# A change to a kernel

A Trainium2 kernel in raw Bass. Each change is traced through the code before it is run; then its result is given, and at the end why.

## The inputs

From the reference program:

~~~python
kernel_name = 'mk_cond_resid_d2_seqx_r2_091e92'
~~~

The reference program's inputs, by name, type and shape:

~~~text
x: float32 [8, 512, 2048]
itok_B_4_50: int32 [8]
itok_B_0_7: int32 [8]
L0_cond_A: float32 [64, 2048, 16]
L0_cond_B: float32 [64, 16, 2048]
L1_cond_W: float32 [2048, 2048]
L1_cond_Wr: float32 [8, 2048]
L1_cond_A: float32 [8, 16, 2048]
L1_cond_B: float32 [8, 2048, 16]
~~~

## The kernel

This version passes the check below. Parts that the changes do not touch are left out, as marked.

~~~python
import concourse.bass as bass
from concourse import mybir
from contextlib import ExitStack
def adapted_moe_lora_kernel(nc, x, adapter_ids, language_ids, A0, B0, W, Wr, A, Bm, out):
    f32, f32r, i32, u32 = mybir.dt.float32, mybir.dt.float32r, mybir.dt.int32, mybir.dt.uint32
    ALU = mybir.AluOpType
    ACT = mybir.ActivationFunctionType
    P = 128
    NB, T, D = x.shape
    NAD, _, R = A0.shape
    E = Wr.shape[0]
    LANG_BIAS, SCALING = 5.0, 2.0
    KT = D // P
    TT = T // P
    ER = E * R
    NAUX = ER + E
    AW = NAUX + R
    LOW = 256
    CW = 512
    HT = T // 2
    HK = KT // 2
    HO = D // 2
    KP = HK // 2
    AG = D + NAUX
    assert NB * R == P and ER == P and KT == 16 and TT == 4 and D == 4 * CW
    NI = 7
    LORA = {1: (0, 0), 3: (1, 1), 4: (1, 2), 6: (0, 1)}
    PLAN = []
# ... lines 29 to 34 left out
    SLOT_OF = {unit: i for i, unit in enumerate(PLAN)}
    UNIT_AT = [SLOT_OF[product, 0, 0] for product in range(NI)]
    SLOTS0, SLOTS = 36, len(PLAN)
    RING, RAWS = 3, 4
    SR = 6
    t_scr = nc.dram_tensor("t_scr", (NI, 2, KP, P, 2, CW), f32, kind="Internal").ap()
    a_scr = nc.dram_tensor("a_scr", (2, P, AG), f32, kind="Internal").ap()
    b0_scr = nc.dram_tensor("b0_scr", (P, KT, 2, P), f32, kind="Internal").ap()
    bt_scr = nc.dram_tensor("bt_scr", (P, 3, HO), f32, kind="Internal").ap()
# ... lines 44 to 67 left out
    with ctx:
        def sem(name):
            return ctx.enter_context(nc.semaphore(name))
        def sb(name, shape, dt, c=ctx):
            return c.enter_context(nc.sbuf_tensor(name, shape, dt))
        ident = sb("ident", [P, P], f32)
        iota = sb("iota", [P, E], f32)
        bias = sb("bias", [P, NB, E], f32)
        awb = sb("awb", [P, KT, 2, AW], f32r)
# ... lines 77 to 91 stand in the diff
        ixf = sb("ixf", [P, TT, 2], f32)
        df = sb("df", [P, TT], f32)
        ex = sb("ex", [P, TT], f32)
        den = sb("den", [P, TT], f32)
        wt2 = sb("wt2", [P, TT, 2], f32)
# ... lines 97 to 140 stand in the diff
        def two(b, q, kp):
# ... lines 142 to 152 stand in the diff
        d_ost = [sem(f"d_ost{c}") for c in range(2)]
        d_u2 = [sem(f"d_u2{c}") for c in range(2)]
        d_u3 = [sem(f"d_u3{c}") for c in range(2)]
        c_tr, c_xc, c_xh, c_xl, c_ax = (sem(n) for n in ("c_tr", "c_xc", "c_xh", "c_xl", "c_ax"))
        c_dl, c_x1, c_h0, c_l0, c_add = (sem(n) for n in ("c_dl", "c_x1", "c_h0", "c_l0", "c_add"))
        c_sph, c_spl, c_wh, c_wl, c_used = (sem(n) for n in ("c_sph", "c_spl", "c_wh", "c_wl", "c_used"))
        c_wt, c_wc, c_id, c_t = (sem(n) for n in ("c_wt", "c_wc", "c_id", "c_t"))
        c_sum, c_eva, c_evd = (sem(n) for n in ("c_sum", "c_eva", "c_evd"))
        c_gp, c_ga, c_gd = (sem(n) for n in ("c_gp", "c_ga", "c_gd"))
        GP, GA, GD = 3, 7, 27
# ... lines 163 to 177 left out
        def wait_used(e, g):
# ... lines 179 to 181 left out
            elif b == 0:
                e.wait_ge(c_sum, 4 * (i // 9) + 4)
# ... lines 184 to 194 stand in the diff
            return 6 if n == 1 else 6 + u % 2
# ... lines 196 to 202 stand in the diff
                else:
                    e.wait_ge(c_gd, GD)
            elif u >= 2:
                e.wait_ge(c_xc, 16 * n + u - 1)
            elif n:
                if u == 0:
                    e.wait_ge(c_gd, GD * n)
                else:
                    e.wait_ge(c_x1, 16 * n)
            for k in range(2):
# ... lines 213 to 219 stand in the diff
            if kp == 0 and n >= 1:
                b = n - 1
                if n == 1:
                    e.wait_ge(c_l0, 16)
                elif q < 2:
                    if n == 2:
                        wait_used(e, SLOTS0 - 1)
# ... lines 227 to 231 left out
            e.wait_ge(c_tr, 16 * n + u + 1)
            e.copy(two(n, q, kp), pb[:, x_bank(n, u), :]).then_inc(c_xc, 1)
        def x_hi(e, n, u):
            q, kp = x_unit(u)
# ... lines 236 to 241 stand in the diff
            e.wait_ge(c_xh, 16 * n + u + 1)
            e.tensor_tensor(out=xal[:, u % 2, :, :].rearrange("p k t -> p (k t)"), in0=two(n, q, kp),
                            in1=xah[:, u % 2, :, :].rearrange("p k t -> p (k t)").bitcast(f32), op=ALU.subtract)\
             .then_inc(c_xl, 1)
        def aux_products(e, n, u):
# ... lines 247 to 265 left out
        def aux_low(e, n, half):
            e.wait_ge(c_ax, 16 * n + 8 * half + 8)
            if half == 0 and n:
                e.wait_ge(c_gp, GP * n)
            e.copy(auxl[:, 2 * half:2 * half + 2, :], pb[:, 4:6, AW:2 * AW]).then_inc(c_ga, 1)
        def aux_sum(e, n, half):
            e.wait_ge(c_ga, GA * n + half + 1)
            e.tensor_tensor(out=aux[:, 2 * half:2 * half + 2, :], in0=pb[:, 4:6, 0:AW],
                            in1=auxl[:, 2 * half:2 * half + 2, :], op=ALU.add).then_inc(c_gd, 1)
        def bx_hi(e, n):
            e.wait_ge(c_gd, GD * n + 2)
            e.copy(st48[:, :, 0:R].bitcast(f32r), aux[:, :, NAUX:AW]).then_inc(c_ga, 1)
            e.copy(st48[:, :, 2 * R:3 * R].bitcast(f32r), aux[:, :, NAUX:AW]).then_inc(c_ga, 1)
        def bx_lo(e, n):
            e.wait_ge(c_ga, GA * n + 4)
            e.tensor_tensor(out=st48[:, :, R:2 * R], in0=aux[:, :, NAUX:AW], in1=st48[:, :, 0:R], op=ALU.subtract)\
             .then_inc(c_gd, 1)
        def bx_transpose(e, n):
            e.wait_ge(c_gd, GD * n + 3)
            e.wait_ge(c_xc, 16 * n + 16)
            for t in range(TT):
                last = e.transpose(pb[:, 6, t * P:(t + 1) * P], st48[:, t, :], ident[:, :])
            last.then_inc(c_gp, 1)
        def bx_keep(e, n):
            e.wait_ge(c_gp, GP * n + 1)
            if n:
                e.wait_ge(c_dl, 16 * n)
# ... lines 293 to 299 stand in the diff
            last.then_inc(c_gp, 1)
        def aux_final(e, n):
            e.wait_ge(c_gp, GP * n + 2)
            for m in range(2):
                e.tensor_tensor(out=aux[:, 2 * m:2 * m + 2, 0:NAUX], in0=aux[:, 2 * m:2 * m + 2, 0:NAUX],
                                in1=pb[:, 4 + m, 0:2 * NAUX].rearrange("p (t n) -> p t n", t=2), op=ALU.add)\
                 .then_inc(c_gd, 1)
# ... lines 307 to 345 left out
        def hg_transpose(e, n):
            e.wait_ge(c_gd, GD * n + 26)
            e.wait_ge(c_x1, 16 * n + 16)
            for t in range(TT):
                last = e.transpose(pb[:, 6, t * P:(t + 1) * P], hg[:, t, :], ident[:, :])
            last.then_inc(c_gp, 1)
        def hg_hi(e, n):
# ... lines 353 to 374 stand in the diff
            for k in range(2):
                at = (q % 2 * HK + 2 * kp + k) * P
                last = e.matmul(pb[:, delta_bank(n, u), k * HT:(k + 1) * HT], a0g[:, at:at + P],
                                bxt[:, q // 2 * HT:(q // 2 + 1) * HT], start=True, stop=True)
            last.then_inc(c_dl, 1)
        def adapt(e, n, u):
            q, kp = delta_unit(n, u)
            e.wait_ge(c_dl, 16 * n + u + 1)
            e.tensor_tensor(out=two(n, q, kp), in0=two(n, q, kp), in1=pb[:, delta_bank(n, u), :], op=ALU.add)\
             .then_inc(c_x1, 1)
# ... lines 385 to 390 stand in the diff
            e.wait_ge(c_h0, u + 1)
            e.tensor_tensor(out=xl0[:, q, 2 * kp:2 * kp + 2, :].rearrange("p k t -> p (k t)"), in0=two(0, q, kp),
                            in1=xh0[:, q, 2 * kp:2 * kp + 2, :].rearrange("p k t -> p (k t)").bitcast(f32),
                            op=ALU.subtract).then_inc(c_l0, 1)
        def add_s1(e, b, half):
            e.wait_ge(c_x1, 16 * b + 16)
# ... lines 397 to 449 left out
        def first_load(e, g):
            c, k = divmod(g, 9)
            if g >= 2:
                if (g - 2) % 9 == 8:
# ... lines 454 to 459 stand in the diff
                     .then_inc(d_raw[g % 2], 16)
                else:
# ... lines 462 to 464 left out
        def add_identity(e, g):
# ... lines 466 to 469 left out
            for h in range(2):
                block = w_raw(g)[:, 2 * h + k % 2, h, :]
                e.tensor_tensor(out=block, in0=block, in1=ident[:, :], op=ALU.add).then_inc(c_id, 1)
        def w_transpose(e, g, h):
            c, k = divmod(g, 9)
            w = w_number(g)
            if h == 0:
                e.wait_ge(d_raw[g % 2], raw_in(g))
                if k // 2 == c:
# ... lines 479 to 484 stand in the diff
        def w_keep(e, g, h):
            w = w_number(g)
# ... lines 487 to 493 left out
        def w_sums(e, g):
# ... lines 495 to 509 left out
        def w_store(e, g):
            w = w_number(g)
            e.wait_ge(c_wc, 2 * w + 2)
            e.dma_start(w_place(g, 0, 2), w_kept(g)[:, :, 0:HT]).then_inc(d_bs[w % 2], 16)
            e.dma_start(w_place(g, 6, 1), w_kept(g)[:, 1:2, HT:CW]).then_inc(d_bs[w % 2], 16)
        def w_sums_store(e, g):
            w = w_number(g)
            e.wait_ge(c_t, 4 * w + 4)
            e.dma_start(w_place(g, 2, 4), tst[:, :, :]).then_inc(d_ts, 16)
        def pair_load(e, g):
# ... lines 520 to 529 left out
            elif s == 1:
                e.wait_ge(c_wl, SLOTS0)
            else:
                e.wait_ge(c_wl, SLOTS0 - 4 + s)
                e.wait_ge(c_t, 4 * (28 + s + 1))
# ... lines 535 to 540 stand in the diff
            e.dma_start(raw[:, s, :, :], source).then_inc(d_raw[s], 16)
        def pair_source(g):
# ... lines 543 to 549 left out
        def pair_hi(e, g):
# ... lines 551 to 561 left out
        def pair_lo(e, g):
            e.wait_ge(c_wh, g + 1)
            e.tensor_tensor(out=pair_split(wl, g), in0=pair_source(g), in1=pair_split(wh, g).bitcast(f32),
                            op=ALU.subtract).then_inc(c_wl, 1)
# ... lines 566 to 568 left out
            return e.matmul(o, l, wh[:, g % RING, k, :], start=False, stop=stop)
        def first_products(e, i, h):
# ... lines 571 to 578 stand in the diff
                toks = slice(t % 2 * P, (t % 2 + 1) * P)
                q = t // 2 * 2 + h
                last = three_products(e, pb[:, t, :], xh0[:, q, k, toks], xl0[:, q, k, toks], i, h,
                                      k == 0 and h == 0, False)
            if h == 1:
                last.then_inc(c_used, 1)
# ... lines 585 to 690 left out
        for product in range(NI):
            for c in range(2):
                SUM_AT[SLOT_OF[(product, None, None) if c == 0 and product in LORA else (product, c, KP - 1)]] = (product, c)
        SPLIT_AT = {}
        for product in range(NI):
# ... lines 696 to 745 stand in the diff
                e.wait_ge(c_ac, 4)
            if g >= 6:
                e.wait_ge(c_al, g - 5)
            for m in range(4):
                at = 4 * (g % 4) + m
                block = a0p[:, at, :, :].rearrange("p b r -> p (b r)") if g < 4 else a0t[:, at * P:(at + 1) * P]
                last = e.transpose(pb[:, g % 2, m * P:(m + 1) * P], block, ident[:, :])
            last.then_inc(c_at, 1)
        def a0_copy(e, g):
            e.wait_ge(c_at, g + 1)
            e.copy(a0t[:, :].rearrange("c (p j) -> c j p", j=KT)[:, 4 * g:4 * g + 4, :],
                   pb[:, g % 2, :].rearrange("c (j p) -> c j p", j=4)).then_inc(c_ac, 1)
        def a0_hi(e, g):
            e.wait_ge(c_at, 4 + g + 1)
            e.copy(a0h[:, 4 * g:4 * g + 4, :].rearrange("p k n -> p (k n)"), pb[:, g % 2, :]).then_inc(c_ah, 1)
        def a0_lo(e, g):
            e.wait_ge(c_ah, g + 1)
            e.tensor_tensor(out=a0l[:, 4 * g:4 * g + 4, :].rearrange("p k n -> p (k n)"), in0=pb[:, g % 2, :],
                            in1=a0h[:, 4 * g:4 * g + 4, :].rearrange("p k n -> p (k n)").bitcast(f32),
                            op=ALU.subtract).then_inc(c_al, 1)
        def a0_rows_hi(e):
            e.wait_ge(c_ac, 4)
            e.copy(arh.bitcast(f32r), a0t[:, :]).then_inc(c_ar, 1)
        def a0_rows_lo(e):
            e.wait_ge(c_ar, 1)
            e.tensor_tensor(out=arl.bitcast(f32r), in0=a0t[:, :], in1=arh, op=ALU.subtract).then_inc(c_ar, 1)
        def g_products(e):
            e.wait_ge(c_al, 4)
            for k in range(KT):
                for s, w in enumerate((a0h, a0l)):
                    last = e.matmul(pb[:, 0, 0:2 * AW], w[:, k, :], awb[:, k, :, :].rearrange("p s n -> p (s n)"),
# ... lines 777 to 784 left out
        def g_hi(e):
            e.wait_ge(c_gx, 2)
            e.copy(gs[0].bitcast(f32r), gx).then_inc(c_gh, 1)
        def g_lo(e):
            e.wait_ge(c_gh, 1)
            e.tensor_tensor(out=gs[1].bitcast(f32r), in0=gx, in1=gs[0], op=ALU.subtract).then_inc(c_gh, 1)
# ... lines 791 to 808 stand in the diff
            e.tensor_copy(lidf[:, :], lid[:, :]).then_inc(c_lang, 1)
            e.wait_ge(c_lang, 1)
            e.tensor_tensor(out=bias[:, :, :], in0=iota[:, :].unsqueeze(1).to_broadcast([P, NB, E]),
                            in1=lidf[:, :].unsqueeze(2).to_broadcast([P, NB, E]), op=ALU.is_equal).then_inc(c_lang, 1)
            e.wait_ge(c_lang, 2)
# ... lines 814 to 886 stand in the diff
            e.wait_ge(c_pool, 2)
            e.affine_select(out=ident[:, :], in_=ident[:, :], compare_op=ALU.not_equal, fill=1.0, base=0,
                            pattern=[[-1, P]], channel_multiplier=1).then_inc(c_pool, 1)
# ... lines 890 to 952 stand in the diff
                    bx_transpose(e, 1)
                if i == 28:
                    aux_adapted(e, 1)
# ... lines 956 to 958 left out
                if more:
                    w_transpose(e, i + 3, 0)
                if i % 9 == 8:
# ... lines 962 to 967 stand in the diff
                    w_transpose(e, i + 3, 1)
                if i % 9 != 8:
                    first_products(e, i, 1)
            for b in range(1, NB):
                n = b + 1
                for i in range(SLOTS):
                    if i == 2:
                        hg_transpose(e, b)
                    if n < NB:
# ... lines 977 to 984 left out
                        if 36 <= i < 52:
                            delta(e, n, i - 36)
                    if is_lora(b, i):
                        gated_products(e, b, i)
# ... lines 989 to 1021 stand in the diff
                    bx_hi(e, 1)
                if i == 27:
                    bx_keep(e, 1)
# ... lines 1025 to 1038 left out
            for b in range(1, NB):
                n = b + 1
                for i in range(SLOTS):
# ... lines 1042 to 1061 left out
                    if n < NB and i in (17, 32):
                        aux_low(e, n, (i - 17) // 15)
# ... lines 1064 to 1105 stand in the diff
                if i == 26:
                    bx_lo(e, 1)
# ... lines 1108 to 1127 left out
            for b in range(1, NB):
                n = b + 1
                for i in range(SLOTS):
# ... lines 1131 to 1163 left out
                    if n < NB and i in (17, 32):
                        aux_sum(e, n, (i - 17) // 15)
# ... lines 1166 to 1183 stand in the diff
                    adapter_rows(e, 1)
                if i in (4, 5):
                    x_load(e, 1, i - 4)
# ... lines 1187 to 1213 left out
            for c in range(2):
                e.wait_ge(d_ost[c], 128 + 32 * (NB - 1))
                e.wait_ge(d_u2[c], 16 * (NB - 1))
                e.wait_ge(d_u3[c], 16 * (NB - 1))
        with nc.Block() as block:
            @block.gpsimd
            def _(e):
                pool_start(e)
# ... lines 1222 to 1248 stand in the diff
def kernel(**inputs):
    import numpy as _np
# ... lines 1251 to 1255 left out
    for name in _INS:
        a = _np.ascontiguousarray(inputs[name])
        arrays[f"in_{name}_dram"] = a
        args.append(nc.dram_tensor(f"in_{name}_dram", a.shape, _mybir.dt.from_np(a.dtype), kind="ExternalInput").ap())
    for i, (shape, dtype) in enumerate(_OUTS):
        dt = _mybir.dt.from_np(_np.dtype(dtype))
        args.append(nc.dram_tensor(f"out_{i}_dram", shape, dt, kind="ExternalOutput").ap())
# ... lines 1263 to 1265 left out
~~~

## The check

Each version is built for the chip and then run in the instruction-level simulator with its race detector on. The run must end, and the outputs must be finite and agree with the reference within bounds. A version can fail by a data race, a semaphore race, a deadlock, NaN or inf, wrong values, a read of memory that it has not written, or a refusal by the build. The simulator fills memory that was never written with NaN and refuses most reads of bytes that still belong to an earlier tile.

## Change 1, to the kernel above

~~~diff
--- before.py
+++ after.py
@@ -77,15 +77,20 @@
         pool_a = sb("pool_a", [P, 4, HK, HT], f32)
         raw = sb("raw", [P, RAWS, 2, CW], f32)
         xst = sb("xst", [P, 2, 2, CW], f32)
+        ost = sb("ost", [P, 4, CW], f32)
+        s1 = ExitStack()
+        bt = sb("bt", [P, D], f32, s1)
+        late = sb("late", [P, HO], f32, s1)
+        s1.close()
         xah = sb("xah", [P, 2, 2, HT], f32r)
         xal = sb("xal", [P, 2, 2, HT], f32r)
+        hgh = sb("hgh", [P, T], f32r)
+        hgl = sb("hgl", [P, T], f32r)
         a0g = sb("a0g", [P, AG], f32r)
         aux = sb("aux", [P, TT, AW], f32)
         auxl = sb("auxl", [P, TT, AW], f32)
         st48 = sb("st48", [P, TT, P], f32)
         bxt = sb("bxt", [P, T], f32r)
-        hgh = sb("hgh", [P, T], f32r)
-        hgl = sb("hgl", [P, T], f32r)
         lg = sb("lg", [P, TT, E], f32)
         mx = sb("mx", [P, TT, E], f32)
         ix = sb("ix", [P, TT, E], u32)
@@ -97,44 +102,42 @@
         oh = sb("oh", [P, TT, 2, E], f32)
         ohw = sb("ohw", [P, TT, 2, E], f32)
         gate = sb("gate", [P, TT, E], f32)
-        ost = sb("ost", [P, 4, CW], f32)
         tst = sb("tst", [P, 4, HT], f32)
         hg = auxl[:, :, 0:ER]
         pb = ctx.enter_context(nc.psum_tensor("pb", [P, 8, CW], f32))
-        s1 = ExitStack()
-        a0t = sb("a0t", [P, D], f32, s1)
-        a0h = sb("a0h", [P, KT, P], f32r, s1)
-        a0l = sb("a0l", [P, KT, P], f32r, s1)
-        an = sb("an", [P, D], f32, s1)
-        wrg = sb("wrg", [P, D], f32, s1)
-        b0n = sb("b0n", [P, D], f32, s1)
-        bn = sb("bn", [P, E, KT, R], f32, s1)
-        bnj = sb("bnj", [P, KT, P], f32, s1)
-        a0n = sb("a0n", [P, NB, KT, R], f32, s1)
-        a0p = sb("a0p", [P, KT, NB, R], f32, s1)
-        bt = sb("bt", [P, D], f32, s1)
-        ids = sb("ids", [1, NB], i32, s1)
-        lid = sb("lid", [P, NB], i32, s1)
-        lidf = sb("lidf", [P, NB], f32, s1)
-        ioi = sb("ioi", [P, E], i32, s1)
-        s1.close()
+        ids = sb("ids", [1, NB], i32)
+        lid = sb("lid", [P, NB], i32)
+        lidf = sb("lidf", [P, NB], f32)
+        ioi = sb("ioi", [P, E], i32)
+        s2 = ExitStack()
+        an = sb("an", [P, D], f32, s2)
+        wrn = sb("wrn", [P, D], f32, s2)
+        b0n = sb("b0n", [P, D], f32, s2)
+        a0t = sb("a0t", [P, D], f32, s2)
+        a0h = sb("a0h", [P, KT, P], f32r, s2)
+        a0l = sb("a0l", [P, KT, P], f32r, s2)
+        a0n = sb("a0n", [P, NB, KT, R], f32, s2)
+        a0p = sb("a0p", [P, KT, NB, R], f32, s2)
+        b0h = sb("b0h", [P, KT, P], f32, s2)
+        b0l = sb("b0l", [P, KT, P], f32, s2)
+        s2.close()
         wh = sb("wh", [P, RING, 2, CW], f32r)
         wl = sb("wl", [P, RING, 2, CW], f32r)
-        s2 = ExitStack()
-        xh0 = sb("xh0", [P, 4, HK, HT], f32r, s2)
-        xl0 = sb("xl0", [P, 4, HK, HT], f32r, s2)
-        s2.close()
+        s3 = ExitStack()
+        xh0 = sb("xh0", [P, 4, HK, HT], f32r, s3)
+        xl0 = sb("xl0", [P, 4, HK, HT], f32r, s3)
+        s3.close()
         pool_b = sb("pool_b", [P, 3, HK, HT], f32)
         sh = sb("sh", [P, SR, 2, HT], f32r)
         sl = sb("sl", [P, SR, 2, HT], f32r)
         u2 = sb("u2", [P, 2, 2, CW], f32)
         u3 = sb("u3", [P, 2, 2, CW], f32)
-        b0h = ost[:, :, :].rearrange("p a n -> p (a n)").rearrange("p (k n) -> p k n", k=KT)
-        b0l = raw[:, 2:4, :, :].rearrange("p a c n -> p (a c n)").rearrange("p (k n) -> p k n", k=KT)
+        bn = ost[:, :, :].rearrange("p t n -> p (t n)").rearrange("p (e j r) -> p e j r", e=E, j=KT)
+        bnj = xst[:, :, :, :].rearrange("p a t n -> p (a t n)").rearrange("p (j n) -> p j n", j=KT)
         arh = a0n[:, :, :, :].rearrange("p b j r -> p (b j r)")
         arl = a0p[:, :, :, :].rearrange("p j b r -> p (j b r)")
-        gxl, gx = wrg[:, 0:NAUX], wrg[:, 256:256 + NAUX]
-        gs = [wrg[:, 512 + 256 * s:512 + 256 * s + NAUX] for s in range(2)]
+        gxl, gx = late[:, 0:NAUX], late[:, 256:256 + NAUX]
+        gs = [late[:, 512 + 256 * s:512 + 256 * s + NAUX] for s in range(2)]
         def quarter(b, q):
             n = BUFS[b][q]
             return pool_a[:, n, :, :] if n < 4 else pool_b[:, n - 4, :, :]
@@ -142,11 +145,14 @@
             return quarter(b, q)[:, 2 * kp:2 * kp + 2, :].rearrange("p k t -> p (k t)")
         def four(b, q, half):
             return quarter(b, q)[:, 4 * half:4 * half + 4, :].rearrange("p k t -> p (k t)")
-        c_pool, c_lang, c_xp, c_sh, c_xd, c_bb = (sem(n) for n in ("c_pool", "c_lang", "c_xp", "c_sh", "c_xd", "c_bb"))
+        c_pool, c_lang, c_ap, c_aph, c_apl, c_bp, c_bph, c_bpl, c_bb = (
+            sem(n) for n in ("c_pool", "c_lang", "c_ap", "c_aph", "c_apl", "c_bp", "c_bph", "c_bpl", "c_bb"))
         c_a0p, c_at, c_ac, c_ah, c_al, c_ar = (sem(n) for n in ("c_a0p", "c_at", "c_ac", "c_ah", "c_al", "c_ar"))
         c_gm, c_gx, c_gh, c_bnj, c_bt, c_btc = (sem(n) for n in ("c_gm", "c_gx", "c_gh", "c_bnj", "c_bt", "c_btc"))
         d_ids, d_lid, d_a, d_b0, d_a0, d_bn = (sem(n) for n in ("d_ids", "d_lid", "d_a", "d_b0", "d_a0", "d_bn"))
-        d_scr, d_ag, d_bc = sem("d_scr"), sem("d_ag"), sem("d_bc")
+        d_b0s, d_as, d_gs, d_bt, d_btd, d_ar, d_ag, d_bc = (
+            sem(n) for n in ("d_b0s", "d_as", "d_gs", "d_bt", "d_btd", "d_ar", "d_ag", "d_bc"))
+        d_x0 = [sem(f"d_x0{n}") for n in range(4)]
         d_x = [sem(f"d_x{n}") for n in range(2)]
         d_raw = [sem(f"d_raw{n}") for n in range(RAWS)]
         d_ts, d_bs = sem("d_ts"), [sem(f"d_bs{n}") for n in range(2)]
@@ -184,11 +190,19 @@
             else:
                 e.wait_ge(c_sum, sum_of(b, PLAN[i][0], PLAN[i][1]))
         x_v = x.rearrange("b (a t p) n -> b a p t n", a=2, p=P)
+        def x_place(n, m):
+            return xst[:, m % 2, :, :] if n or m % 4 < 2 else ost[:, 2 * (m % 2):2 * (m % 2) + 2, :]
         def x_load(e, n, m):
-            if n or m >= 2:
+            half, cols = m // 4, m % 4
+            if n == 0:
+                if m >= 4:
+                    e.wait_ge(c_tr, 2 * m - 6)
+            elif n == 1 and m < 2:
+                e.wait_ge(c_bt, 4)
+            else:
                 e.wait_ge(c_tr, 16 * n + 2 * m - 2)
-            half, cols = m // 4, m % 4
-            e.dma_start(xst[:, m % 2, :, :], x_v[n, half, :, :, cols * CW:(cols + 1) * CW]).then_inc(d_x[m % 2], 16)
+            e.dma_start(x_place(n, m), x_v[n, half, :, :, cols * CW:(cols + 1) * CW])\
+             .then_inc(d_x[m % 2] if n else d_x0[m % 4], 16)
         def x_unit(u):
             return u // 4, u % 4
         def x_bank(n, u):
@@ -196,7 +210,10 @@
         def x_transpose(e, n, u):
             m = u // 2
             if u % 2 == 0:
-                e.wait_ge(d_x[m % 2], 16 * (4 * n + m // 2 + 1))
+                if n:
+                    e.wait_ge(d_x[m % 2], 16 * (4 * (n - 1) + m // 2 + 1))
+                else:
+                    e.wait_ge(d_x0[m % 4], 16 * (m // 4 + 1))
             if n == 1:
                 if u:
                     e.wait_ge(c_xc, 16 + u)
@@ -213,7 +230,7 @@
                 for t in range(2):
                     at = (u % 2 * 2 + k) * P
                     last = e.transpose(pb[:, x_bank(n, u), (2 * k + t) * P:(2 * k + t + 1) * P],
-                                       xst[:, m % 2, t, at:at + P], ident[:, :])
+                                       x_place(n, m)[:, t, at:at + P], ident[:, :])
             last.then_inc(c_tr, 1)
         def x_keep(e, n, u):
             q, kp = x_unit(u)
@@ -236,6 +253,8 @@
             e.wait_ge(c_xc, 16 * n + u + 1)
             if 16 * n + u >= 2:
                 e.wait_ge(c_ax, 16 * n + u - 1)
+            if n == 1 and u == 0:
+                e.wait_ge(d_bt, 16)
             e.copy(xah[:, u % 2, :, :].rearrange("p k t -> p (k t)"), two(n, q, kp)).then_inc(c_xh, 1)
         def x_lo(e, n, u):
             q, kp = x_unit(u)
@@ -293,7 +312,10 @@
             e.copy(bxt[:, :], pb[:, 6, :]).then_inc(c_ga, 1)
         def aux_adapted(e, n):
             e.wait_ge(c_ga, GA * n + 5)
-            e.wait_ge(d_ag, 96 if n == 0 else 96 + 48 * n)
+            e.wait_ge(d_ag, 48 * n + 48)
+            if n == 0:
+                e.wait_ge(c_x1, 12)
+                e.wait_ge(c_btc, 4)
             for t in range(TT):
                 last = e.matmul(pb[:, 4 + t // 2, t % 2 * NAUX:(t % 2 + 1) * NAUX], bxt[:, t * P:(t + 1) * P],
                                 a0g[:, D:AG], start=True, stop=True)
@@ -353,22 +375,31 @@
             e.wait_ge(c_gp, GP * n + 3)
             if n:
                 wait_used(e, pair_of(n, 0) - 1)
+            else:
+                e.wait_ge(d_btd, 16)
             e.copy(hgh[:, :], pb[:, 6, :]).then_inc(c_ga, 1)
         def hg_lo(e, n):
             e.wait_ge(c_ga, GA * n + 7)
             e.tensor_tensor(out=hgl[:, :], in0=pb[:, 6, :], in1=hgh[:, :].bitcast(f32), op=ALU.subtract)\
              .then_inc(c_gd, 1)
         def delta_unit(n, u):
-            return (u % 4, u // 4) if n == 0 else (u // 4, u % 4)
+            return ((0, 2, 1, 3)[u % 4], u // 4) if n == 0 else (u // 4, u % 4)
         def delta_bank(n, u):
-            return (6, 4, 5)[u % 3] if n < 2 else x_bank(n, u)
+            if n == 0:
+                return 6 if u >= 12 or u % 2 == 0 else 4
+            return (6, 4, 5)[u % 3] if n == 1 else x_bank(n, u)
         def delta(e, n, u):
             q, kp = delta_unit(n, u)
             if u == 0:
                 e.wait_ge(c_ga, GA * n + 5)
-            elif n < 2 and u < 3:
+                if n == 0:
+                    e.wait_ge(d_ar, 48)
+            elif n == 0:
+                if u >= 2:
+                    e.wait_ge(c_x1, u if u >= 13 else u - 1)
+            elif n == 1 and u < 3:
                 e.wait_ge(c_gd, GD * n + 5)
-            elif n < 2:
+            elif n == 1:
                 e.wait_ge(c_x1, 16 * n + u - 2)
             elif u >= 2:
                 e.wait_ge(c_x1, 16 * n + u - 1)
@@ -385,6 +416,10 @@
         def first_hi(e, u):
             q, kp = delta_unit(0, u)
             e.wait_ge(c_x1, u + 1)
+            if u == 0:
+                e.wait_ge(c_gm, 1)
+                e.wait_ge(d_b0s, 32)
+                e.wait_ge(d_as, 32)
             e.copy(xh0[:, q, 2 * kp:2 * kp + 2, :].rearrange("p k t -> p (k t)"), two(0, q, kp)).then_inc(c_h0, 1)
         def first_lo(e, u):
             q, kp = delta_unit(0, u)
@@ -454,6 +489,8 @@
                     e.wait_ge(c_wl, g - 1)
                 else:
                     e.wait_ge(c_wt, 2 * w_number(g - 2) + 2)
+            if g == 8:
+                e.wait_ge(d_bt, 16)
             for w in range(2):
                 if k == 8:
                     e.dma_start(raw[:, g % 2, 0, w * HT:(w + 1) * HT], bt_scr[:, w, c * HT:(c + 1) * HT])\
@@ -479,6 +516,8 @@
                     e.wait_ge(c_id, 4 * c + 2 * (k % 2) + 2)
             if w or h:
                 e.wait_ge(c_wc, 2 * w + h)
+            else:
+                e.wait_ge(c_xc, 16)
             for j in range(4):
                 last = e.transpose(pb[:, 7, j * P:(j + 1) * P], w_raw(g)[:, j, h, :], ident[:, :])
             last.then_inc(c_wt, 1)
@@ -535,6 +574,8 @@
                 e.wait_ge(d_bs[s - 2], 32 * 16)
             product, c, kp = PLAN[i]
             if c is None:
+                if g == SLOTS0 + SLOT_OF[1, None, None]:
+                    e.wait_ge(d_btd, 16)
                 source = bt_scr[:, LORA[product][1], :].rearrange("p (c n) -> p c n", c=2)
             else:
                 source = t_scr[product, c, kp]
@@ -571,8 +612,8 @@
             c, k = divmod(i, 9)
             if h == 0:
                 e.wait_ge(c_wl, i + 1)
-            if c == 0 and h == 0 and k % 2 == 0:
-                e.wait_ge(c_l0, 2 * k + 4)
+            if c == 0 and k % 2 == 0:
+                e.wait_ge(c_l0, 2 * k + 2 + 2 * h)
             for t in range(TT):
                 if c and k == 0 and h == 0:
                     e.wait_ge((c_evd, c_eva)[t % 2], 2 * c - 1 + t // 2)
@@ -696,50 +737,75 @@
             for kp in range(KP):
                 at = UNIT_AT[product] + (1, 3)[kp] if kp < 2 else SLOT_OF[product, 1, kp - 2] + 1
                 SPLIT_AT[at] = (product + 1, kp)
+        DELTAS0 = {0: (4, 5, 6), 1: (7, 8, 9), 2: (10, 11), 3: (12, 13), 4: (14, 15)}
         X_AT = {at: u for u, at in enumerate((5, 6, 8, 9, 11, 12, 14, 15, 18, 19, 21, 22, 26, 27, 29, 30))}
         AUX_AT = {at + 2: u for at, u in X_AT.items()}
         LOAD_AT = {2: 0, 3: 1, 7: 2, 10: 3, 13: 4, 16: 5, 20: 6, 23: 7}
         def adapter_rows(e, n):
             e.wait_ge(c_dl, 16 * n)
+            e.wait_ge(c_gp, GP * (n - 1) + 2)
+            if n == 1:
+                e.wait_ge(d_as, 32)
+                e.wait_ge(d_gs, 32)
             for row, part in G_ROWS:
                 e.dma_start(a0g[row:row + R, :].bitcast(f32), a_scr[part, n * R:(n + 1) * R, :]).then_inc(d_ag, 16)
         def adapter_columns(e, n):
             e.wait_ge(c_ax, 16 * n)
+            if n == 1:
+                e.wait_ge(d_b0s, 32)
             e.dma_start(awb[:, :, :, NAUX:AW].bitcast(f32), b0_scr[:, :, :, n * R:(n + 1) * R]).then_inc(d_bc, 16)
         G_ROWS = ((0, 0), (R, 0), (2 * R, 1))
         def small_transpose(e, m):
             if m == 0:
                 e.wait_ge(d_a, 32)
+            if m >= 2:
+                e.wait_ge(c_apl, m - 1)
+            for k in range(2):
+                cols = slice((2 * m + k) * P, (2 * m + k + 1) * P)
+                e.transpose(pb[:, m % 2, k * NAUX:k * NAUX + ER], an[:, cols], ident[:, :])
+                last = e.transpose(pb[:, m % 2, k * NAUX + ER:(k + 1) * NAUX], wrn[0:E, cols], ident[0:E, 0:E])
+            last.then_inc(c_ap, 1)
+        def small_hi(e, m):
+            e.wait_ge(c_ap, m + 1)
+            e.copy(awb[:, 2 * m:2 * m + 2, 0, 0:NAUX], pb[:, m % 2, 0:2 * NAUX].rearrange("p (k n) -> p k n", k=2))\
+             .then_inc(c_aph, 1)
+        def small_lo(e, m):
+            e.wait_ge(c_aph, m + 1)
+            e.tensor_tensor(out=awb[:, 2 * m:2 * m + 2, 1, 0:NAUX],
+                            in0=pb[:, m % 2, 0:2 * NAUX].rearrange("p (k n) -> p k n", k=2),
+                            in1=awb[:, 2 * m:2 * m + 2, 0, 0:NAUX].bitcast(f32), op=ALU.subtract).then_inc(c_apl, 1)
+        def b0_transpose(e, m):
+            if m == 0:
                 e.wait_ge(d_b0, 16 * NB)
             if m >= 2:
-                e.wait_ge(c_xd, m - 1)
-            for k in (2 * m, 2 * m + 1):
-                cols = slice(k * P, (k + 1) * P)
-                e.transpose(pb[:, k % 4, 0:ER], an[:, cols], ident[:, :])
-                e.transpose(pb[:, k % 4, ER:NAUX], wrg[0:E, cols], ident[0:E, 0:E])
-                last = e.transpose(pb[:, k % 4, NAUX:NAUX + P], b0n[:, cols], ident[:, :])
-            last.then_inc(c_xp, 1)
-        def two_banks(m):
-            return slice(2 * m, 2 * m + 2), slice(m % 2 * 2, m % 2 * 2 + 2)
-        def small_hi(e, m):
-            k, bank = two_banks(m)
-            e.wait_ge(c_xp, m + 1)
-            e.copy(awb[:, k, 0, 0:NAUX], pb[:, bank, 0:NAUX])
-            e.copy(b0h[:, k, :].bitcast(f32r), pb[:, bank, NAUX:NAUX + P]).then_inc(c_sh, 1)
-        def small_lo(e, m):
-            k, bank = two_banks(m)
-            e.wait_ge(c_sh, m + 1)
-            e.tensor_tensor(out=awb[:, k, 1, 0:NAUX], in0=pb[:, bank, 0:NAUX], in1=awb[:, k, 0, 0:NAUX].bitcast(f32),
-                            op=ALU.subtract)
-            e.tensor_tensor(out=b0l[:, k, :].bitcast(f32r), in0=pb[:, bank, NAUX:NAUX + P], in1=b0h[:, k, :],
-                            op=ALU.subtract).then_inc(c_xd, 1)
+                e.wait_ge(c_bpl, m - 1)
+            for k in range(4):
+                last = e.transpose(pb[:, 2 + m % 2, k * P:(k + 1) * P], b0n[:, (4 * m + k) * P:(4 * m + k + 1) * P],
+                                   ident[:, :])
+            last.then_inc(c_bp, 1)
+        def b0_hi(e, m):
+            e.wait_ge(c_bp, m + 1)
+            e.copy(b0h[:, 4 * m:4 * m + 4, :].rearrange("p k n -> p (k n)").bitcast(f32r), pb[:, 2 + m % 2, :])\
+             .then_inc(c_bph, 1)
+        def b0_lo(e, m):
+            e.wait_ge(c_bph, m + 1)
+            e.tensor_tensor(out=b0l[:, 4 * m:4 * m + 4, :].rearrange("p k n -> p (k n)").bitcast(f32r),
+                            in0=pb[:, 2 + m % 2, :], in1=b0h[:, 4 * m:4 * m + 4, :].rearrange("p k n -> p (k n)"),
+                            op=ALU.subtract).then_inc(c_bpl, 1)
+        def b0_columns_hi(e):
+            e.wait_ge(c_bph, 4)
+            e.copy(awb[:, :, 0, NAUX:AW], b0h[:, :, 0:R]).then_inc(c_bb, 1)
+        def b0_columns_lo(e):
+            e.wait_ge(c_bb, 1)
+            e.wait_ge(c_bpl, 4)
+            e.tensor_copy(awb[:, :, 1, NAUX:AW], b0l[:, :, 0:R]).then_inc(c_bb, 1)
         def a0_order(e):
             e.wait_ge(d_a0, 16 * NB)
             e.tensor_copy(a0p[:, :, :, :], a0n[:, :, :, :].rearrange("p b j r -> p j b r")).then_inc(c_a0p, 1)
         def a0_transpose(e, g):
             if g == 0:
                 e.wait_ge(c_a0p, 1)
-                e.wait_ge(c_xd, 8)
+                e.wait_ge(c_apl, 8)
             if 2 <= g < 6:
                 e.wait_ge(c_ac, g - 1)
             if g == 4:
@@ -791,18 +857,27 @@
         def bt_transpose(e, q):
             if q == 0:
                 e.wait_ge(c_bnj, E)
-            if q >= 2:
-                e.wait_ge(c_btc, q - 1)
+                e.wait_ge(c_gd, 2)
+            else:
+                e.wait_ge(c_btc, q)
             for j in range(4):
-                last = e.transpose(pb[:, 2 + q % 2, j * P:(j + 1) * P], bnj[:, 4 * q + j, :], ident[:, :])
+                last = e.transpose(pb[:, 5, j * P:(j + 1) * P], bnj[:, 4 * q + j, :], ident[:, :])
             last.then_inc(c_bt, 1)
         def bt_copy(e, q):
             e.wait_ge(c_bt, q + 1)
             e.copy(bt[:, :].rearrange("c (p j) -> c j p", j=KT)[:, 4 * q:4 * q + 4, :],
-                   pb[:, 2 + q % 2, :].rearrange("c (j p) -> c j p", j=4)).then_inc(c_btc, 1)
+                   pb[:, 5, :].rearrange("c (j p) -> c j p", j=4)).then_inc(c_btc, 1)
         def bt_difference(e):
             e.wait_ge(c_btc, 4)
-            e.tensor_tensor(out=an[:, 0:HO], in0=bt[:, 0:HO], in1=bt[:, HO:D], op=ALU.subtract).then_inc(c_btc, 1)
+            e.wait_ge(d_gs, 32)
+            e.wait_ge(d_ag, 48)
+            e.tensor_tensor(out=late[:, :], in0=bt[:, 0:HO], in1=bt[:, HO:D], op=ALU.subtract).then_inc(c_btc, 1)
+        def bt_store(e):
+            e.wait_ge(c_btc, 4)
+            e.dma_start(bt_scr[:, 0:2, :], bt[:, :].rearrange("p (w n) -> p w n", w=2)).then_inc(d_bt, 16)
+        def bt_difference_store(e):
+            e.wait_ge(c_btc, 5)
+            e.dma_start(bt_scr[:, 2, :], late[:, :]).then_inc(d_btd, 16)
         def bias_columns(e):
             e.wait_ge(c_pool, 4)
             e.wait_ge(d_lid, 16)
@@ -814,73 +889,117 @@
             e.tensor_scalar(bias[:, :, :], bias[:, :, :], LANG_BIAS, None, ALU.mult).then_inc(c_lang, 1)
         def pe_start(e):
             e.wait_ge(c_pool, 3)
-            for s in range(8):
-                x_transpose(e, 0, s)
-                small_transpose(e, s)
+            for u in range(4):
+                x_transpose(e, 0, u)
+            for m in range(8):
+                small_transpose(e, m)
+                if m % 2:
+                    x_transpose(e, 0, 4 + m // 2)
+            for m in range(4):
+                b0_transpose(e, m)
+            for g in range(4):
+                a0_transpose(e, g)
             for s in range(8):
                 x_transpose(e, 0, 8 + s)
-                a0_transpose(e, s)
+                if s < 4:
+                    a0_transpose(e, 4 + s)
                 aux_products(e, 0, s)
-            aux_products(e, 0, 8)
             g_products(e)
-            aux_products(e, 0, 9)
-            for q in range(4):
-                bt_transpose(e, q)
-                aux_products(e, 0, 10 + q)
-            aux_products(e, 0, 14)
-            aux_products(e, 0, 15)
+            for u in range(8, 16):
+                aux_products(e, 0, u)
+            w_transpose(e, 0, 0)
+            bx_transpose(e, 0)
+            w_transpose(e, 0, 1)
+            delta(e, 0, 0)
+            delta(e, 0, 1)
+            w_transpose(e, 1, 0)
+            delta(e, 0, 2)
+            delta(e, 0, 3)
+            w_transpose(e, 1, 1)
+            w_transpose(e, 2, 0)
+            w_transpose(e, 2, 1)
         def act_start(e):
-            for m in range(2):
+            for m in range(4):
                 x_load(e, 0, m)
-            for s in range(8):
-                x_keep(e, 0, s)
-                small_hi(e, s)
-                if s % 2:
-                    x_load(e, 0, (s + 3) // 2)
-            e.wait_ge(c_sh, 8)
-            e.copy(awb[:, :, 0, NAUX:AW], b0h[:, :, 0:R]).then_inc(c_bb, 1)
+            for u in range(4):
+                x_keep(e, 0, u)
+                if u % 2:
+                    x_load(e, 0, 4 + u // 2)
+            for m in range(8):
+                small_hi(e, m)
+                if m % 2:
+                    x_keep(e, 0, 4 + m // 2)
+                if m in (3, 7):
+                    x_load(e, 0, 6 + m // 4)
+            for m in range(4):
+                b0_hi(e, m)
+            b0_columns_hi(e)
+            for u in range(2):
+                x_hi(e, 0, u)
+            for g in range(4):
+                a0_copy(e, g)
             for s in range(8):
                 x_keep(e, 0, 8 + s)
                 if s < 4:
-                    a0_copy(e, s)
-                else:
-                    a0_hi(e, s - 4)
-                x_hi(e, 0, s)
-                if s in (1, 3):
-                    x_load(e, 0, (s + 11) // 2)
-            x_hi(e, 0, 8)
+                    a0_hi(e, s)
+                if s == 4:
+                    a0_rows_hi(e)
+                x_hi(e, 0, s + 2)
             aux_low(e, 0, 0)
-            a0_rows_hi(e)
-            x_hi(e, 0, 9)
             g_low(e)
             x_hi(e, 0, 10)
             g_hi(e)
-            for q in range(4):
-                bt_copy(e, q)
-                x_hi(e, 0, 11 + q)
-            x_hi(e, 0, 15)
+            for u in range(11, 16):
+                x_hi(e, 0, u)
+            aux_low(e, 0, 1)
+            bx_hi(e, 0)
+            w_keep(e, 0, 0)
+            bx_keep(e, 0)
+            w_keep(e, 0, 1)
+            pair_hi(e, 0)
+            w_keep(e, 1, 0)
+            for u in range(4):
+                first_hi(e, u)
+            w_keep(e, 1, 1)
+            pair_hi(e, 1)
+            w_keep(e, 2, 0)
+            w_keep(e, 2, 1)
         def dve_start(e):
             bias_columns(e)
+            for m in range(8):
+                small_lo(e, m)
+            for m in range(4):
+                b0_lo(e, m)
+            b0_columns_lo(e)
+            for u in range(2):
+                x_lo(e, 0, u)
             for s in range(8):
-                small_lo(e, s)
-            e.wait_ge(c_bb, 1)
-            e.wait_ge(c_xd, 8)
-            e.tensor_copy(awb[:, :, 1, NAUX:AW], b0l[:, :, 0:R]).then_inc(c_bb, 1)
-            a0_order(e)
-            for s in range(8):
-                if s >= 4:
-                    a0_lo(e, s - 4)
-                x_lo(e, 0, s)
-            x_lo(e, 0, 8)
+                if s < 4:
+                    a0_lo(e, s)
+                if s == 4:
+                    a0_rows_lo(e)
+                x_lo(e, 0, s + 2)
             aux_sum(e, 0, 0)
-            a0_rows_lo(e)
-            x_lo(e, 0, 9)
             g_sum(e)
             x_lo(e, 0, 10)
             g_lo(e)
-            for q in range(5):
-                x_lo(e, 0, 11 + q)
-            bt_difference(e)
+            for u in range(11, 16):
+                x_lo(e, 0, u)
+            add_identity(e, 0)
+            aux_sum(e, 0, 1)
+            bx_lo(e, 0)
+            add_identity(e, 1)
+            adapt(e, 0, 0)
+            for u in range(1, 4):
+                adapt(e, 0, u)
+                first_lo(e, u - 1)
+            first_lo(e, 3)
+            pair_lo(e, 0)
+            pair_lo(e, 1)
+            w_sums(e, 0)
+            w_sums(e, 1)
+            for g in (2, 3):
+                add_identity(e, g)
         def pool_start(e):
             e.memset(ident[:, :], 0.0).then_inc(c_pool, 1)
             e.iota(ioi[:, :], pattern=[[1, E]], base=0, channel_multiplier=0).then_inc(c_pool, 1)
@@ -890,63 +1009,64 @@
             e.tensor_copy(iota[:, :], ioi[:, :]).then_inc(c_pool, 1)
             e.memset(a0g[:, :].bitcast(f32), 0.0).then_inc(c_pool, 1)
             e.memset(st48[:, :, :], 0.0).then_inc(c_pool, 1)
+            e.wait_ge(d_a0, 16 * NB)
+            e.tensor_copy(a0p[:, :, :, :], a0n[:, :, :, :].rearrange("p b j r -> p j b r")).then_inc(c_a0p, 1)
             e.wait_ge(d_bn, 16)
             for m in range(E):
                 e.tensor_copy(bnj[:, :, m * R:(m + 1) * R], bn[:, m, :, :]).then_inc(c_bnj, 1)
         def sp_start(e):
             e.dma_start(ids[:, :], adapter_ids.rearrange("(a n) -> a n", a=1)).then_inc(d_ids, 16)
+            e.dma_start(an[:, :], A.rearrange("e r d -> (e r) d")).then_inc(d_a, 16)
+            e.dma_start(wrn[0:E, :], Wr).then_inc(d_a, 16)
+            e.wait_ge(d_ids, 16)
+            adapter = []
+            for b in range(NB):
+                adapter.append(e.value_load(ids[0:1, b:b + 1], min_val=0, max_val=NAD - 1))
+                e.dma_start(b0n[b * R:(b + 1) * R, :], B0[bass.ds(adapter[b], 1), :, :].rearrange("a r d -> (a r) d"))\
+                 .then_inc(d_b0, 16)
             e.dma_start(lid[:, :], language_ids.rearrange("(a n) -> a n", a=1).to_broadcast([P, NB])).then_inc(d_lid, 16)
-            e.dma_start(an[:, :], A.rearrange("e r d -> (e r) d")).then_inc(d_a, 16)
-            e.dma_start(wrg[0:E, :], Wr).then_inc(d_a, 16)
-            e.wait_ge(d_ids, 16)
-            adapter = [e.value_load(ids[0:1, b:b + 1], min_val=0, max_val=NAD - 1) for b in range(NB)]
-            for b, a in enumerate(adapter):
-                e.dma_start(b0n[b * R:(b + 1) * R, :], B0[bass.ds(a, 1), :, :].rearrange("a r d -> (a r) d"))\
-                 .then_inc(d_b0, 16)
             for b, a in enumerate(adapter):
                 e.dma_start(a0n[:, b, :, :], A0[bass.ds(a, 1), :, :].rearrange("a (p j) r -> p (a j) r", p=P))\
                  .then_inc(d_a0, 16)
-            e.dma_start(bn[:, :, :, :], Bm.rearrange("e (p j) r -> p e j r", p=P)).then_inc(d_bn, 16)
+            e.wait_ge(c_bpl, 4)
+            for s, t in enumerate((b0h, b0l)):
+                e.dma_start(b0_scr[:, :, s, :], t[:, :, :]).then_inc(d_b0s, 16)
+            e.wait_ge(c_tr, 10)
             for g in range(2):
                 first_load(e, g)
-            e.wait_ge(c_xd, 8)
-            for s, t in enumerate((b0h, b0l)):
-                e.dma_start(b0_scr[:, :, s, :], t).then_inc(d_scr, 16)
             e.wait_ge(c_ar, 2)
             e.wait_ge(c_pool, 5)
             for row, part in G_ROWS:
-                e.dma_start(a0g[row:row + R, 0:D].bitcast(f32), (arh, arl)[part][0:R, :]).then_inc(d_ag, 16)
+                e.dma_start(a0g[row:row + R, 0:D].bitcast(f32), (arh, arl)[part][0:R, :]).then_inc(d_ar, 16)
             for s, t in enumerate((arh, arl)):
-                e.dma_start(a_scr[s, :, 0:D], t).then_inc(d_scr, 16)
+                e.dma_start(a_scr[s, :, 0:D], t).then_inc(d_as, 16)
+            e.wait_ge(c_tr, 16)
+            e.dma_start(bn, Bm.rearrange("e (p j) r -> p e j r", p=P)).then_inc(d_bn, 16)
             e.wait_ge(c_gh, 2)
             for row, part in G_ROWS:
                 e.dma_start(a0g[row:row + R, D:AG].bitcast(f32), gs[part][0:R, :]).then_inc(d_ag, 16)
             for s in range(2):
-                e.dma_start(a_scr[s, :, D:AG], gs[s]).then_inc(d_scr, 16)
-            e.wait_ge(c_btc, 5)
-            e.dma_start(bt_scr[:, 0:2, :], bt[:, :].rearrange("p (w n) -> p w n", w=2)).then_inc(d_scr, 16)
-            e.dma_start(bt_scr[:, 2, :], an[:, 0:HO]).then_inc(d_scr, 16)
-            e.wait_ge(d_scr, 16 * 8)
-            e.wait_ge(d_ag, 96)
+                e.dma_start(a_scr[s, :, D:AG], gs[s]).then_inc(d_gs, 16)
+            for g in (2, 3):
+                first_load(e, g)
+            w_store(e, 0)
+            first_load(e, 4)
+            w_store(e, 1)
+            w_sums_store(e, 0)
+            w_sums_store(e, 1)
+            w_store(e, 2)
+            adapter_columns(e, 1)
         def pe_main(e):
-            w_transpose(e, 0, 0)
-            bx_transpose(e, 0)
-            w_transpose(e, 0, 1)
-            aux_adapted(e, 0)
-            delta(e, 0, 0)
-            w_transpose(e, 1, 0)
-            for u in range(1, 4):
-                delta(e, 0, u)
-            w_transpose(e, 1, 1)
-            w_transpose(e, 2, 0)
-            w_transpose(e, 2, 1)
             for i in range(SLOTS0):
                 more = i + 3 < SLOTS0 and (i + 3) % 9 != 8
-                if i in (0, 2, 4):
-                    for u in range(4):
-                        delta(e, 0, 2 * i + 4 + u)
-                if i == 6:
+                if i == 3:
+                    aux_adapted(e, 0)
+                for u in DELTAS0.get(i, ()):
+                    delta(e, 0, u)
+                if i == 7:
                     hg_transpose(e, 0)
+                if i in (1, 2):
+                    bt_transpose(e, 2 * i - 2)
                 if 9 <= i < 25:
                     x_transpose(e, 1, i - 9)
                 if i == 27:
@@ -962,6 +1082,8 @@
                     first_gated(e, i)
                 else:
                     first_products(e, i, 0)
+                if i in (1, 2):
+                    bt_transpose(e, 2 * i - 1)
                 if 10 <= i < 26:
                     aux_products(e, 1, i - 10)
                 if more:
@@ -989,33 +1111,23 @@
                     else:
                         products(e, b, i)
         def act_main(e):
-            aux_low(e, 0, 1)
-            bx_hi(e, 0)
-            w_keep(e, 0, 0)
-            bx_keep(e, 0)
-            w_keep(e, 0, 1)
-            pair_hi(e, 0)
-            w_keep(e, 1, 0)
-            for u in range(4):
-                first_hi(e, u)
-            w_keep(e, 1, 1)
-            pair_hi(e, 1)
-            w_keep(e, 2, 0)
-            w_keep(e, 2, 1)
             for i in range(SLOTS0):
                 more = i + 3 < SLOTS0 and (i + 3) % 9 != 8
                 pair_hi(e, i + 2)
-                if i in (0, 2, 4):
-                    for u in range(4):
-                        first_hi(e, 2 * i + 4 + u)
-                if i == 4:
+                for u in DELTAS0.get(i, ()):
+                    first_hi(e, u)
+                if i in (1, 2):
+                    bt_copy(e, 2 * i - 2)
+                if i == 5:
                     gate_exp(e, 0)
-                if i == 6:
+                if i == 7:
                     hg_hi(e, 0)
                 if 9 <= i < 25:
                     x_keep(e, 1, i - 9)
                 if more:
                     w_keep(e, i + 3, 0)
+                if i in (1, 2):
+                    bt_copy(e, 2 * i - 1)
                 if 9 <= i < 25:
                     x_hi(e, 1, i - 9)
                 if i == 26:
@@ -1064,42 +1176,28 @@
                     if i in SUM_AT and SUM_AT[i][0] == 0:
                         keep_sum(e, b, SUM_AT[i][1])
         def dve_main(e):
-            add_identity(e, 0)
-            aux_sum(e, 0, 1)
-            bx_lo(e, 0)
-            add_identity(e, 1)
-            aux_final(e, 0)
-            pair_lo(e, 0)
-            w_sums(e, 0)
-            adapt(e, 0, 0)
-            for u in range(1, 4):
-                adapt(e, 0, u)
-                first_lo(e, u - 1)
-            first_lo(e, 3)
-            pair_lo(e, 1)
-            w_sums(e, 1)
-            for g in (2, 3):
-                add_identity(e, g)
             for i in range(SLOTS0):
                 pair_lo(e, i + 2)
-                if i in (0, 2, 4):
-                    adapt(e, 0, 2 * i + 4)
-                    for u in range(1, 4):
-                        adapt(e, 0, 2 * i + 4 + u)
-                        first_lo(e, 2 * i + 3 + u)
-                    first_lo(e, 2 * i + 7)
+                if i == 3:
+                    aux_final(e, 0)
+                for u in DELTAS0.get(i, ()):
+                    adapt(e, 0, u)
+                for u in DELTAS0.get(i, ()):
+                    first_lo(e, u)
                 if 29 <= i < 35:
                     for u in range(3 * (i - 29), min(3 * (i - 29) + 3, 16)):
                         adapt(e, 1, u)
                 if i + 2 < SLOTS0 and (i + 2) % 9 != 8:
                     w_sums(e, i + 2)
                 if i == 3:
+                    bt_difference(e)
+                if i == 4:
                     top_two(e, 0)
-                if i == 4:
+                if i == 5:
                     gate_weights(e, 0)
-                if i == 5:
+                if i == 6:
                     gated(e, 0)
-                if i == 6:
+                if i == 7:
                     hg_lo(e, 0)
                 if 9 <= i < 25:
                     x_lo(e, 1, i - 9)
@@ -1166,18 +1264,12 @@
                     if i in SUM_AT and SUM_AT[i][0] >= 1:
                         add_sum(e, b, *SUM_AT[i])
         def sp_main(e):
-            for g in (2, 3):
-                first_load(e, g)
-            w_store(e, 0)
-            w_sums_store(e, 0)
-            first_load(e, 4)
-            w_store(e, 1)
-            w_sums_store(e, 1)
-            w_store(e, 2)
-            adapter_columns(e, 1)
             for i in range(SLOTS0):
                 if i + 2 < SLOTS0 and (i + 2) % 9 != 8:
                     w_sums_store(e, i + 2)
+                if i == 3:
+                    bt_store(e)
+                    bt_difference_store(e)
                 if i + 5 < SLOTS0:
                     first_load(e, i + 5)
                 if i == 6:
@@ -1222,27 +1314,18 @@
             @block.sync
             def _(e):
                 sp_start(e)
+                sp_main(e)
             @block.scalar
             def _(e):
                 act_start(e)
+                act_main(e)
             @block.vector
             def _(e):
                 dve_start(e)
+                dve_main(e)
             @block.tensor
             def _(e):
                 pe_start(e)
-        with nc.Block() as block:
-            @block.sync
-            def _(e):
-                sp_main(e)
-            @block.scalar
-            def _(e):
-                act_main(e)
-            @block.vector
-            def _(e):
-                dve_main(e)
-            @block.tensor
-            def _(e):
                 pe_main(e)
 _INS = ["x", "itok_B_4_50", "itok_B_0_7", "L0_cond_A", "L0_cond_B", "L1_cond_W", "L1_cond_Wr", "L1_cond_A", "L1_cond_B"]
 _OUTS = [((8, 512, 2048), "float32")]
~~~

### Trace

1. The hunks in order.
 - Allocation: `ost` moves up. `bt`+`late` (s1) share bytes with `xah`,`xal`,`hgh`,`hgl`. The s2 group lies under `wh`,`wl`,`xh0`,`xl0`. `b0h`,`b0l` get their own bytes. `bn` views `ost`, `bnj` views `xst`. `gx`,`gs` go to `late`.
 - Semaphores: `c_ap..c_bpl` replace `c_xp,c_sh,c_xd`. `d_scr` splits into `d_b0s,d_as,d_gs,d_bt,d_btd`. `d_ar` and four `d_x0` are new.
 - `x_place`/`x_load`/`x_transpose`: four stages for n=0.
 - `x_hi`, `aux_adapted`, `hg_hi`, `delta_*`, `first_hi`, `first_load`, `w_transpose`, `pair_load`, `first_products`: waits and banks 4, 5, 6.
 - Starts: small banks 0,1; B0 banks 2,3; bt bank 5; `a0p` ordered on Pool; new sequences.
 - Mains: `DELTAS0`, bt at i=1,2, gate chain one slot later, the two Blocks merged.

2. Space. `bt` 8192 + `late` 4096 = 12288 bytes; `xah`+`xal` 8192 + `hgh`+`hgl` 4096 = 12288. The s2 group is 10·8192 = 81920. `wh`+`wl`+`xh0`+`xl0` = 24576+65536 = 90112, equal to the old eleven 8 KiB tiles, which also had the small ones on top. No growth.

3. x staging. Loads m=0..3 take `xst` 0, 1 and the `ost` halves. Load m=4 waits `c_tr` 2·4-6 = 2 (units 0, 1 read m=0); m=7 waits 8. ACT issues them after keeps 1, 3, 5 and 7, so each is reachable. Unit 8 waits `d_x0[0]` at 32. The second increment is issued only after the transpose that waited for 16, so no count mixes. For n=1, `d_x[m % 2]` starts at 16·(0+m//2+1), which agrees.

4. Do `bn`/`bnj` collide with x? SP has `e.wait_ge(c_tr, 16)` before the `bn` load. Pool copies into `xst` after `d_bn`. `x_load(1, 0)` and `(1, 1)` wait `c_bt` 4, when all of `bnj` has been transposed. Output use of `ost` comes behind PE products that follow `bt_transpose`, which waited `c_bnj` E. Closed.

5. `late` and `bt`. `bt_transpose(0)` waits `c_gd` 2, hence `c_ax` 16, so `xah`/`xal` are free before `bt_copy`. `bt_difference` overwrites `gs` after `d_gs` 32 and `d_ag` 48. `hg_hi(0)` waits `d_btd` 16. `x_hi(1,0)` waits `d_bt` 16. Does that cover the DVE read of `bt` too? ACT already passed `d_btd` at i=7, whose store followed `c_btc` 5. Closed.

6. `wh`/`wl` lie on `an`,`wrn`,`b0n`. ACT's `small_hi(7)` waited `c_ap` 8 and `b0_hi(3)` waited `c_bp` 4, so the transposes have read. `xh0` covers `a0t`,`a0h`,`a0l`,`a0n`: `first_hi(0)` waits `c_gm` 1, `d_as` 32, `d_b0s` 32. The a0g loads from `arh`/`arl` count on `d_ar`, waited at 48 by `delta(0,0)`, which leads to `c_x1`. `xl0` (57344 on) covers `a0p`,`b0h`,`b0l` and follows `c_h0`. Closed.

7. Early PSUM. Small m≥2 waits `c_apl` m-1; `a0_transpose(0)` waits `c_apl` 8. B0 m≥2 waits `c_bpl` m-1. A0 g=4 waits `c_ac` 4, g=6 waits `c_al` 1. ACT at s=0: keep 8, `a0_hi(0)` (`c_at` 5), `x_hi(2)` (`c_ax` 1); PE at s=0 supplies all three. Middle s=4: `a0_rows_hi` then `x_hi(6)` needs `c_ax` 5, and DVE has done `x_lo(5)` at s=3. Last s=7: `x_hi(9)` needs `c_ax` 8, supplied by PE s=7. The waits inside `aux_products` are left out; `c_bb` still totals 2.

8. Delta banks. u=0 bank 6, u=1 bank 4 (`bx_transpose` waited `c_gd` 3, so `aux_sum` has read). u=2 waits `c_x1` 1; u=11 waits 10 (u=9 used bank 4); u=12 waits 11 (u=10 used bank 6); u=13..15 wait u. `aux_adapted(0)` into banks 4, 5 waits `c_x1` 12 and `c_btc` 4. Twelve deltas are issued by i=2 and four bt copies by then, so PE can pass at i=3. `w_transpose(0,0)` waits `c_xc` 16 for bank 7.

9. Is the reduced `c_l0` wait enough? `delta_unit` orders q as 0,2,1,3. h=0 reads q 0 and 2: units 2k, 2k+1, count 2k+2. h=1 reads q 1 and 3: count 2k+4. k=0: 2, 4. k=6: 14, 16, with unit 15 issued at i=4. Odd k shares kp with k-1. Exact.

10. Start-to-main cycles. PE `delta(2)` waits adapt 0 and `delta(3)` adapt 1. DVE then blocks on `first_lo(0)`, ACT on `w_keep(1,0)`, fed by PE's `w_transpose(1,0)`, which precedes `delta(2)`. SP's `first_load(3)` needs `c_wt` 4, given after `delta(3)`; then `w_store(0)` frees the kept slot. `first_load(4)` needs `w_transpose(2,1)`; `w_sums(0)` follows `pair_lo(1)`, whose `pair_hi(1)` precedes `w_keep(2,0)` on ACT. No cycle shows; the waits inside `w_keep` and `w_sums` are left out.

11. Main i=1: PE's `bt_transpose(1)` needs `bt_copy(0)`, placed on ACT before `w_keep(4,0)`, whose transpose PE issued earlier. SP i=3: `bt_store` needs `c_btc` 4, the difference store needs DVE i=3. DVE i=3 needs loads g=5 and sum store 4, issued at SP i=0 and i=2. `first_load(8)` follows with `d_bt` 16. Gate chain: `top_two` 4, exp and weights 5, gated 6, hg 7, first gated product at 8. Counts `c_ga` 5, 6, 7 keep their order.

12. The removed barrier. Who now orders Pool's `st48` memset before `bx_hi`? Nothing waits `c_pool` 6. Pool's next instruction is the `a0p` copy with `c_a0p`, which PE waits for, and ACT follows through `c_at`. The Trainium skill's GPSIMD page says a core starts N+1 only after finishing its own share of N, and an instruction completes only when all eight cores are done with writes landed. So `c_a0p` implies the memset. `iota` and `ident` are covered by `c_pool` 4 and 3, and `a0g` by `c_pool` 5.

13. Scratch. `adapter_columns(1)` waits `d_b0s` 32. `adapter_rows(1)` waits `d_as`, `d_gs`, `c_dl` 16 and `c_gp` 2, so `a0g` is free and the `d_ag` 48 waits are past: DVE's is ordered by `c_btc` 5 on SP. `aux_adapted(1)` waits 96 = 48+48. Part 2 of `bt_scr` waits `d_btd`.

14. Weighing: every byte overlay and bank reuse followed has a wait behind it, and no count is off. The riskiest access is `bx_hi`/`bx_transpose` on `st48` without the Block barrier, closed by the `c_a0p` wait in `a0_transpose(0)`. Next is `bt` over `xah`, closed by `d_bt` and `d_btd`. The forecast is a pass; what remains open is in omitted waits.

Verdict before the run: it passes the check (chance of passing: 81 in 100).

### Result

The version passed the check.

## Why change 1 passed

A near version failed with a semaphore race:

~~~text
SemaphoreRace: SP (I-295) waits for semaphore $130 d_bt >= 16, which can be met by SP (I-290) (incremented it to 16) and also by SP (I-292) (incremented it to 32): on hardware the wait may pass after either.
~~~

From that version to this one:

~~~diff
--- before.py
+++ after.py
@@ -151,6 +151,6 @@
         c_gm, c_gx, c_gh, c_bnj, c_bt, c_btc = (sem(n) for n in ("c_gm", "c_gx", "c_gh", "c_bnj", "c_bt", "c_btc"))
         d_ids, d_lid, d_a, d_b0, d_a0, d_bn = (sem(n) for n in ("d_ids", "d_lid", "d_a", "d_b0", "d_a0", "d_bn"))
-        d_b0s, d_as, d_gs, d_bt, d_ar, d_ag, d_bc = (
-            sem(n) for n in ("d_b0s", "d_as", "d_gs", "d_bt", "d_ar", "d_ag", "d_bc"))
+        d_b0s, d_as, d_gs, d_bt, d_btd, d_ar, d_ag, d_bc = (
+            sem(n) for n in ("d_b0s", "d_as", "d_gs", "d_bt", "d_btd", "d_ar", "d_ag", "d_bc"))
         d_x0 = [sem(f"d_x0{n}") for n in range(4)]
         d_x = [sem(f"d_x{n}") for n in range(2)]
@@ -255,5 +255,5 @@
                 e.wait_ge(c_ax, 16 * n + u - 1)
             if n == 1 and u == 0:
-                e.wait_ge(d_bt, 32)
+                e.wait_ge(d_bt, 16)
             e.copy(xah[:, u % 2, :, :].rearrange("p k t -> p (k t)"), two(n, q, kp)).then_inc(c_xh, 1)
         def x_lo(e, n, u):
@@ -377,5 +377,5 @@
                 wait_used(e, pair_of(n, 0) - 1)
             else:
-                e.wait_ge(d_bt, 32)
+                e.wait_ge(d_btd, 16)
             e.copy(hgh[:, :], pb[:, 6, :]).then_inc(c_ga, 1)
         def hg_lo(e, n):
@@ -576,5 +576,5 @@
             if c is None:
                 if g == SLOTS0 + SLOT_OF[1, None, None]:
-                    e.wait_ge(d_bt, 32)
+                    e.wait_ge(d_btd, 16)
                 source = bt_scr[:, LORA[product][1], :].rearrange("p (c n) -> p c n", c=2)
             else:
@@ -878,5 +878,5 @@
         def bt_difference_store(e):
             e.wait_ge(c_btc, 5)
-            e.dma_start(bt_scr[:, 2, :], late[:, :]).then_inc(d_bt, 16)
+            e.dma_start(bt_scr[:, 2, :], late[:, :]).then_inc(d_btd, 16)
         def bias_columns(e):
             e.wait_ge(c_pool, 4)
~~~

The riskiest point is `bt`'s trip through DRAM. SP issues `bt_store`, then `bt_difference_store`, without waiting for the first to finish. `first_load` for g = 8 then reads `bt_scr` parts 0 and 1 behind `if g == 8: e.wait_ge(d_bt, 16)`.

In the near version both stores counted on `d_bt`. The message gives the counts: I-290 raises it to 16, I-292 to 32, and I-295 waits for 16. Matching these ids to the two stores and to the g = 8 wait is a reading of the code; the semaphore and values fit.

The Trainium skill's DMA page states the rule: a DMA posts its 16 in parts from engines that finish independently, so two DMAs in flight on one semaphore can fill a count before the first has landed. Loading incomplete rows of `bt_scr` on a chip is thus possible; not run.

Here the difference store ends in `.then_inc(d_btd, 16)`, so only `bt_store` raises `d_bt`, and 16 means that it has landed. The readers divide accordingly: `x_hi`, which overwrites `bt`, waits `d_bt` 16. `hg_hi(0)`, which overwrites `late`, waits `d_btd` 16, and so does SP in `pair_load` at product 1's gated load, ahead of the later pair load of part 2. The near version's waits for 32 on these were full totals, and the message does not name them.

The trace in hindsight. The forecast was right. Steps 5 and 13 carried it: they tie `bt`, `late` and part 2 to `d_bt` and `d_btd`, and order the `d_ag` 48 waits before the next increments. The recounts agree: 12288 bytes on each side, twelve deltas by i = 2, `c_l0` 14 and 16 at k = 6, 96 = 48+48. One gap: step 11 quotes `d_bt` 16 for g = 8 but never asks whether the second store, in flight at once, could fill that count, which is the near version's fault. Steps 7 and 10 leaned on omitted waits in `aux_products`, `w_keep` and `w_sums`; the run settles the deadlock doubt. Step 12's use of `c_a0p` to cover the `st48` memset is an inference from the GPSIMD page; the pass settles it for the checker only.

To carry over. When one semaphore for several DMAs is split, or DMAs are added to it, check for each wait below the total whether a later DMA on that semaphore may be in flight before the DMAs that the wait counts have landed.
